# TensorE's hand-over from routing to the expert loop: expert-table register loads, a wait on the row dispatch, and a longer clock-warming burst

A Trainium2 kernel in raw Bass, reviewed for correctness before it was run.

## The reference

~~~python
import numpy as np
import jax
import jax.numpy as jnp
def _softmax(x, axis=-1):
    return jax.nn.softmax(x, axis=axis)
def _gelu(x):
    return jax.nn.gelu(x, approximate=True)
def _silu(x):
    return jax.nn.silu(x)
def _sigmoid(x):
    return jax.nn.sigmoid(x)
def _layernorm(x, axis=-1, eps=1e-05):
    m = jnp.mean(x, axis=axis, keepdims=True)
    v = jnp.var(x, axis=axis, keepdims=True)
    return (x - m) / jnp.sqrt(v + eps)
def _scatter_add(tgt, idx, src, axis=0):
    return tgt.at[idx].add(src)
def _segment_sum(src, seg, n):
    return jax.ops.segment_sum(src, seg, n)
kernel_name = 'mk_flamingo_gated_d1_seqx_r8_ab13e3'
def setup_inputs(seed: int=0):
    np.random.seed(seed)
    _w = jnp.asarray
    def _rec_inputs():
        import jax
        import jax.numpy as jnp
        _rk = jax.random.key(seed)
        x = 0.0002417 + 0.9998 * jax.random.normal(jax.random.fold_in(_rk, 1), (16, 64, 128), jnp.float32)
        _lenS = 64 - jax.random.randint(jax.random.fold_in(_rk, 7), (16,), 0, max(1, 64 // 4) + 1, jnp.int32)
        _lenS2 = 64 - jax.random.randint(jax.random.fold_in(_rk, 8), (16,), 0, max(1, 64 // 4) + 1, jnp.int32)
        _ctx_1024P = jax.random.normal(jax.random.fold_in(_rk, 11), (16, 16, 128), jnp.float32)
        _ctx_1024c = jax.random.dirichlet(jax.random.fold_in(_rk, 511), 0.3 * jnp.ones((16,), jnp.float32), (16, 64))
        _ctx_1024t = jnp.einsum('bsk,bkd->bsd', _ctx_1024c, _ctx_1024P)
        _ctx_1024t = _ctx_1024t * jax.lax.rsqrt(jnp.mean(jnp.square(_ctx_1024t)) + 1e-12) * 0.953939
        ctx_1024 = 7.22013e-05 + 1.00017 * (_ctx_1024t + 0.3 * jax.random.normal(jax.random.fold_in(_rk, 611), (16, 64, 128), jnp.float32))
        _g = jax.random.normal(jax.random.fold_in(_rk, 9001), (2, 1), jnp.float32)
        _g = jnp.sign(_g) * jnp.maximum(jnp.abs(_g), 1.0) + (_g == 0) * 1.0
        g_xattn = _g[0]
        g_ffn = _g[1]
        return (x, ctx_1024, g_xattn, g_ffn)
    x, ctx_1024, g_xattn, g_ffn = _rec_inputs()
    def _L0_xattn_setup():
        import jax, jax.numpy as jnp
        import numpy as np
        D_MODEL = 128
        B, S = (4, 256)
        key = jax.random.key(seed)
        ks = jax.random.split(key, 10)
        s = 1.0 / np.sqrt(D_MODEL)
        return {'k': jax.random.normal(ks[0], (B, S, D_MODEL), jnp.float32), 'v': jax.random.normal(ks[1], (B, S, D_MODEL), jnp.float32), 'q': jax.random.normal(ks[2], (B, S, D_MODEL), jnp.float32), 'Wk': jax.random.normal(ks[3], (D_MODEL, D_MODEL), jnp.float32) * s, 'Wv': jax.random.normal(ks[4], (D_MODEL, D_MODEL), jnp.float32) * s, 'bv': jnp.zeros((D_MODEL,), jnp.float32), 'Wq': jax.random.normal(ks[5], (D_MODEL, D_MODEL), jnp.float32) * s, 'bq': jnp.zeros((D_MODEL,), jnp.float32), 'Wo': jax.random.normal(ks[6], (D_MODEL, D_MODEL), jnp.float32) * s, 'bo': jnp.zeros((D_MODEL,), jnp.float32)}
    _L0_xattn_all = _L0_xattn_setup()
    _L0_xattn_in = {k: v for k, v in _L0_xattn_all.items() if k in ('Wk', 'Wv', 'bv', 'Wq', 'bq', 'Wo', 'bo')}
    del _L0_xattn_all
    def _L0_ffn_setup():
        import jax, jax.numpy as jnp
        import numpy as np
        NUM_EXPERTS = 8
        TOP_K = 2
        key = jax.random.key(seed)
        ks = jax.random.split(key, 6)
        B, S, D, F = (2, 256, 128, 512)
        E = NUM_EXPERTS
        sd = 1.0 / np.sqrt(D)
        sf = 1.0 / np.sqrt(F)
        return {'x': jax.random.normal(ks[0], (B, S, D), dtype=jnp.float32), 'gate_w': jax.random.normal(ks[1], (E, D), dtype=jnp.float32) * sd, 'w1': jax.random.uniform(ks[2], (F, E, D), dtype=jnp.float32, minval=-sd, maxval=sd), 'b1': jax.random.uniform(ks[3], (E, F), dtype=jnp.float32, minval=-sd, maxval=sd), 'w2': jax.random.uniform(ks[4], (D, E, F), dtype=jnp.float32, minval=-sf, maxval=sf), 'b2': jax.random.uniform(ks[5], (E, D), dtype=jnp.float32, minval=-sf, maxval=sf)}
    _L0_ffn_all = _L0_ffn_setup()
    _L0_ffn_in = {k: v for k, v in _L0_ffn_all.items() if k in ('gate_w', 'w1', 'b1', 'w2', 'b2')}
    del _L0_ffn_all
    return {'x': x, 'ctx_1024': ctx_1024, 'g_xattn': g_xattn, 'g_ffn': g_ffn, 'L0_xattn_Wk': _L0_xattn_in['Wk'], 'L0_xattn_Wv': _L0_xattn_in['Wv'], 'L0_xattn_bv': _L0_xattn_in['bv'], 'L0_xattn_Wq': _L0_xattn_in['Wq'], 'L0_xattn_bq': _L0_xattn_in['bq'], 'L0_xattn_Wo': _L0_xattn_in['Wo'], 'L0_xattn_bo': _L0_xattn_in['bo'], 'L0_ffn_gate_w': _L0_ffn_in['gate_w'], 'L0_ffn_w1': _L0_ffn_in['w1'], 'L0_ffn_b1': _L0_ffn_in['b1'], 'L0_ffn_w2': _L0_ffn_in['w2'], 'L0_ffn_b2': _L0_ffn_in['b2']}
def reference(x, ctx_1024, g_xattn, g_ffn, L0_xattn_Wk, L0_xattn_Wv, L0_xattn_bv, L0_xattn_Wq, L0_xattn_bq, L0_xattn_Wo, L0_xattn_bo, L0_ffn_gate_w, L0_ffn_w1, L0_ffn_b1, L0_ffn_w2, L0_ffn_b2):
    import jax
    import jax.numpy as jnp
    def _L0_xattn_ref(k, v, q, Wk, Wv, bv, Wq, bq, Wo, bo):
        import jax, jax.numpy as jnp
        import numpy as np
        D_MODEL = 128
        B, S = (4, 256)
        kp = jnp.einsum('bsd,ed->bse', k, Wk)
        vp = jnp.einsum('bsd,ed->bse', v, Wv) + bv
        qp = jnp.einsum('bsd,ed->bse', q, Wq) + bq
        scale = 1.0 / jnp.sqrt(jnp.float32(kp.shape[-1]))
        scores = jnp.einsum('bqd,bkd->bqk', qp, kp) * scale
        probs = jax.nn.softmax(scores, axis=-1)
        ctx = jnp.einsum('bqk,bkd->bqd', probs, vp)
        return jnp.einsum('bqd,ed->bqe', ctx, Wo) + bo
    def _L0_ffn_ref(x, gate_w, w1, b1, w2, b2):
        import jax, jax.numpy as jnp
        import numpy as np
        NUM_EXPERTS = 8
        TOP_K = 2
        logits = jnp.einsum('bsd,ed->bse', x, gate_w)
        probs = jax.nn.softmax(logits, axis=-1)
        topk_probs, topk_idx = jax.lax.top_k(probs, TOP_K)
        oh = jax.nn.one_hot(topk_idx, NUM_EXPERTS, dtype=x.dtype)
        h = jnp.einsum('bsd,fed,bske->bskf', x, w1, oh)
        h = h + jnp.take(b1, topk_idx, axis=0)
        h = jax.nn.gelu(h)
        y = jnp.einsum('bskf,def,bske->bskd', h, w2, oh)
        y = y + jnp.take(b2, topk_idx, axis=0)
        out = jnp.sum(y * topk_probs[..., None], axis=-2)
        return out
    x = x + jnp.tanh(g_xattn[0]) * _L0_xattn_ref(ctx_1024, ctx_1024, _layernorm(x, axis=-1), L0_xattn_Wk, L0_xattn_Wv, L0_xattn_bv, L0_xattn_Wq, L0_xattn_bq, L0_xattn_Wo, L0_xattn_bo)
    x = x + jnp.tanh(g_ffn[0]) * _L0_ffn_ref(_layernorm(x, axis=-1), L0_ffn_gate_w, L0_ffn_w1, L0_ffn_b1, L0_ffn_w2, L0_ffn_b2)
    return x
_drawn_inputs = setup_inputs
def setup_inputs(seed=0):
    import zlib
    import numpy as np
    out = dict(_drawn_inputs(seed))
    spreads = {'L0_xattn_bv': (0.0, 0.1), 'L0_xattn_bq': (0.0, 0.39), 'L0_xattn_bo': (0.0, 0.1)}
    factors = {'L0_ffn_b1': 7.97, 'L0_ffn_b2': 5.598}
    for name, (base, spread) in spreads.items():
        noise = np.random.default_rng([zlib.crc32(name.encode()), seed]).standard_normal(out[name].shape)
        drawn = base * np.exp(spread * noise) if base else spread * noise
        out[name] = jnp.asarray(drawn.astype(out[name].dtype))
    for name, factor in factors.items():
        out[name] = (out[name] * factor).astype(out[name].dtype)
    return out
~~~

## The kernel before

This version passed the check below.

Parts that the change does not touch are left out, as marked.

~~~python
from contextlib import ExitStack
import concourse.bass as bass
from concourse import mybir
ALU = mybir.AluOpType
ACT = mybir.ActivationFunctionType
AX_X = mybir.AxisListType.X
F32, F16, BF16 = mybir.dt.float32, mybir.dt.float16, mybir.dt.bfloat16
I32, U32 = mybir.dt.int32, mybir.dt.uint32
P = 128
BATCH, SEQ = 16, 64
TOKENS = BATCH * SEQ
TILES = TOKENS // P
SIZES = [2, 2, 2, 2]
GROUPS = len(SIZES)
STARTS = [sum(SIZES[:g]) for g in range(GROUPS + 1)]
PIECES = [(0, 2), (2, 4), (4, 8)]
PARTS = 4
EXPERTS, TOP_K, FF = 8, 2, 512
BLOCKS = FF // P
SLOTS = TOP_K * TOKENS
SLOT_TILE = P
EDGES = TOKENS // SLOT_TILE
REGION = TOKENS + SLOT_TILE
PAD_ROW = EXPERTS * REGION
N_TILES = (SLOTS - EXPERTS) // SLOT_TILE + EXPERTS
CLOCK_START, CLOCK_ROWS = 6, 8
AHEAD = 8
LOADS = 4
LANES = 32
HID_PS, HIDS, XS = 3, 3, 3
LAG = 2
ROW = P + 2
TARGET, GATE = P, P + 1
NO_TARGET = 4 * SLOTS
EPS = 1e-5
WSCALE = 16.0
SCORE_SCALE = float(P) ** -0.5
(NORM_T, COPY_NORM_T, QUERIES, COPY_QUERIES, SCORES, MAXIMUM, EXPONENT, PROBS_T, COPY_PROBS_T, ATTEND, RESIDUAL, RSTD2,
 CENTRE, CENTRED_T, COPY_CENTRED_T, HIGH, ROUTE, CHOOSE, LOW, RANKS, EXP_LOGITS, TWICE, FILL, SEND) = range(24)
W1_HIGH = 24
VALUES, COPY_VALUES, NUMBERS = range(25, 28)
TIMES = [-1.2, -0.2, 2.2, 3.0, 4.0, 5.8, 5.2, 5.0, 7.2, 6.9, 9.2, 9.0,
         10.7, 10.8, 10.9, 11.7, 11.1, 14.4, 14.9, 15.5, 13.6, 15.7, 15.8, 15.9]
OFFSETS = [0, 2.7, 6.0, 8.7]
PART_TIMES = [[7.2, 14.1, 16.1, 23.1], [-12.0, 2.7], [2.3, 6.7], [6]]
ORDER = sorted([(TIMES[step] + OFFSETS[g], step, g) for step in range(24) for g in range(GROUPS)]
               + [(PART_TIMES[k][i], W1_HIGH + k, i) for k in range(len(PART_TIMES)) for i in range(len(PART_TIMES[k]))])
ORDER = [(step, g) for _, step, g in ORDER]
WQ, WK, WV, WOT, GATEW, BQ, BV, BO, GX, GF, B1 = 0, P, 2 * P, 3 * P, 4 * P, 4 * P + 8, 4 * P + 9, 4 * P + 10, 5 * P + 10, 5 * P + 11, 5 * P + 12
WCOLS = B1 + EXPERTS * BLOCKS
def gated_block(nc, x, ctx_t, wpack, b2, w1, w2, out):
    ctx = ExitStack()
    with ctx:
        def sb(name, shape, dt):
            return ctx.enter_context(nc.sbuf_tensor(name, shape, dt))
        def sem(name):
            return ctx.enter_context(nc.semaphore(name))
        rows_dram = nc.dram_tensor("dispatched", [PAD_ROW + SLOT_TILE, ROW], I32, kind="Internal").ap()
        results_dram = nc.dram_tensor("results", [SLOTS, P], F32, kind="Internal").ap()
        ident = sb("ident", [P, P], F32)
        ident16 = sb("ident16", [P, P], F16)
        before = sb("before", [P, P], BF16)
        ones = sb("ones", [P, P], BF16)
        iota_i = sb("iota_i", [P, EXPERTS], I32)
        region_i = sb("region_i", [P, EXPERTS], I32)
        region = sb("region", [P, EXPERTS], F32)
        target = sb("target", [P, TILES, TOP_K], I32)
        pad_rows = sb("pad_rows", [P, ROW], I32)
        pad_from = sb("pad_from", [1, EXPERTS], I32)
        minus_half = sb("minus_half", [P, TILES], F32)
        lane_i = sb("lane_i", [P, 1], I32)
        lane_at = sb("lane_at", [P, 1], F32)
        lane = sb("lane", [P, 1], F32)
        tile_i = sb("tile_i", [P, N_TILES, EXPERTS], I32)
        tile_no = sb("tile_no", [P, N_TILES, EXPERTS], F32)
        edge_i = sb("edge_i", [P, EXPERTS, EDGES], I32)
        edge = sb("edge", [P, EXPERTS, EDGES], F32)
        upto = sb("upto", [P, EXPERTS, EXPERTS], F32)
        x_sb = sb("x_sb", [P, TILES, P], F32)
        ctx_sb = sb("ctx_sb", [P, TOKENS], F32)
        wp = sb("wp", [P, WCOLS], F32)
        b2_in = sb("b2_in", [2 * LANES, P], F32)
        w1_sb = sb("w1_sb", [P, EXPERTS, FF], F32)
        w2_sb = sb("w2_sb", [P, EXPERTS, FF], F32)
        w1_hi = sb("w1_hi", [P, EXPERTS, FF], F16)
        w1_lo = sb("w1_lo", [P, EXPERTS, FF], F16)
        b2_16 = sb("b2_16", [P, P], F16)
        fused = sb("fused", [P, 3 * P + 1], F32)
        tanhs = sb("tanhs", [P, 2], F32)
        gelu_first = sb("gelu_first", [P, 2], F32)
        out_bias = sb("out_bias", [P, P], F32)
        x_bias = sb("x_bias", [P, TILES, P], F32)
        stats = sb("stats", [P, TILES, 6], F32)
        meanvar = sb("meanvar", [P, TILES, 2], F32)
        var_eps = sb("var_eps", [P, TILES], F32)
        rstd = sb("rstd", [P, TILES], F32)
        xn = sb("xn", [P, TILES, P], F32)
        xn_t = sb("xn_t", [P, TOKENS], F32)
        q_t = sb("q_t", [P, TOKENS], F32)
        v_sb = sb("v_sb", [P, TILES, P + 1], F32)
        s_max = sb("s_max", [P, TILES], F32)
        s_sub = sb("s_sub", [P, TILES, SEQ], F32)
        probs = sb("probs", [P, TILES, P], F32)
        p_t = sb("p_t", [P, TOKENS], F32)
        rden = sb("rden", [P, TILES], F32)
        neg_x1 = sb("neg_x1", [P, TILES, P], F32)
        stats2 = sb("stats2", [P, TILES, 6], F32)
        meanvar2 = sb("meanvar2", [P, TILES, 2], F32)
        var_eps2 = sb("var_eps2", [P, TILES], F32)
        rstd2 = sb("rstd2", [P, TILES], F32)
        centred = sb("centred", [P, TILES, P], F32)
        centred_t = sb("centred_t", [P, TOKENS], F32)
        logits = sb("logits", [P, TILES, EXPERTS], F32)
        sorted_l = sb("sorted_l", [P, TILES, EXPERTS], F32)
        index = sb("index", [P, TILES, EXPERTS], U32)
        choice = sb("choice", [P, TILES, TOP_K, EXPERTS], F32)
        chosen = sb("chosen", [P, TILES, EXPERTS], BF16)
        shifted = sb("shifted", [P, TILES, EXPERTS], F32)
        exps = sb("exps", [P, TILES, EXPERTS], F32)
        exp_sum = sb("exp_sum", [P, TILES], F32)
        exp_rec = sb("exp_rec", [P, TILES], F32)
        gate_scale = sb("gate_scale", [P, 1], F32)
        place = sb("place", [P, TILES, EXPERTS], F32)
        place_k = sb("place_k", [P, TILES, TOP_K, EXPERTS], F32)
        slot_f = sb("slot_f", [P, TILES, TOP_K], F32)
        slot = sb("slot", [P, TOP_K * TILES], U32)
        rows = sb("rows", [P, TILES, TOP_K, ROW], I32)
        counts = sb("counts", [P, EXPERTS], F32)
        over = sb("over", [P, EXPERTS, EDGES], F32)
        n_tiles = sb("n_tiles", [P, EXPERTS], F32)
        upto_n = sb("upto_n", [P, EXPERTS, EXPERTS], F32)
        ends = sb("ends", [P, EXPERTS], F32)
        past = sb("past", [P, N_TILES, EXPERTS], F32)
        past_n = sb("past_n", [P, N_TILES, EXPERTS], F32)
        tile_e = sb("tile_e", [P, N_TILES], F32)
        tile_base = sb("tile_base", [P, N_TILES], F32)
        tile_row = sb("tile_row", [P, N_TILES], F32)
        tile_row2 = sb("tile_row2", [P, N_TILES], F32)
        tile_rows = sb("tile_rows", [P, N_TILES], I32)
        tile_experts = sb("tile_experts", [P, N_TILES], I32)
        sel = sb("sel", [P, N_TILES], F16)
        in_rows = sb("in_rows", [P, N_TILES, ROW], I32)
        xs_t = sb("xs_t", [P, XS, 2, SLOT_TILE], F16)
        hid = sb("hid", [P, HIDS, BLOCKS, SLOT_TILE], F32)
        y_sb = sb("y_sb", [P, N_TILES, P], F32)
        row_parts, in_parts = rows[:].bitcast(F16), in_rows[:].bitcast(F16)
        res = sb("res", [P, TILES, TOP_K, P], F32)
        out_sb = sb("out_sb", [P, TILES, P], F32)
        bank = [ctx.enter_context(nc.psum_tensor(f"bank{i}", [P, 512], F32)) for i in range(8)]
        v_bank = [bank[1], bank[5]]
        once = bank[0]
        xnt_bank = bank[4]
        q_bank = bank[7]
        turn = [bank[1], bank[5]]
        probs_bank = [bank[2], bank[6]]
        score = [bank[3], bank[0]]
        LOGIT = max(SIZES) * P
        RANK, COUNT = LOGIT + max(SIZES) * EXPERTS, 0
        xs_ps = [bank[0], bank[4]]
        hid_ps = [bank[1], bank[5], bank[3]]
        y_ps = [bank[2], bank[6]]
        chunks = [slice(2 * i, 2 * i + 2) for i in range(4)]
        POOL_CHUNK = 1
        ld_x, ld_ctx, ld_w = [sem(f"ld_x{i}") for i in range(len(PIECES))], sem("ld_ctx"), sem("ld_w")
        ld_b, ld_w1, ld_w2 = sem("ld_b"), sem("ld_w1"), sem("ld_w2")
        pool_set, ident_ok, probs_zero, consts = sem("pool_set"), sem("ident_ok"), sem("probs_zero"), sem("consts")
        dve_set, ones_ok, pads_set, iotas, eps_added = sem("dve_set"), sem("ones_ok"), sem("pads_set"), sem("iotas"), sem("eps_added")
        zeroed = sem("zeroed")
        fused_ps, fused_ok, tanh_ok = sem("fused_ps"), sem("fused_ok"), sem("tanh_ok")
        bias_ok, xbias_ok = sem("bias_ok"), sem("xbias_ok")
        dve = sem("dve")
        var_ok, rstd_ok, xn_ok = sem("var_ok"), sem("rstd_ok"), sem("xn_ok")
        v_ps, v_ok, v_ones = sem("v_ps"), sem("v_ok"), sem("v_ones")
        xnt_ps, xnt_ok, q_ps, q_ok = sem("xnt_ps"), sem("xnt_ok"), sem("q_ps"), sem("q_ok")
        s_ps, sub_ok, prob_ok = sem("s_ps"), sem("sub_ok"), sem("prob_ok")
        pt_ps, pt_ok, o_ps = sem("pt_ps"), sem("pt_ok"), sem("o_ps")
# ... lines 177 to 180 left out
        group_done = sem("group_done")
        sent, issued = sem("sent"), sem("issued")
        padded, pads_ok, filled = sem("padded"), sem("pads_ok"), sem("filled")
        count_ps, table_ok = sem("count_ps"), sem("table_ok")
        w1hi_ok, w1_ok, b2hi_ok, b2_ok = sem("w1hi_ok"), sem("w1_ok"), sem("b2hi_ok"), sem("b2_ok")
        loaded = [sem(f"loaded{t}") for t in range(N_TILES)]
        xs_in_ps, xs_ok, hid_in_ps, hid_ok = sem("xs_in_ps"), sem("xs_ok"), sem("hid_in_ps"), sem("hid_ok")
        y_in_ps, y_ok = sem("y_in_ps"), sem("y_ok")
# ... lines 189 to 193 left out
        HALF = TILES // 2
# ... lines 195 to 200 left out
        def tokens(g):
            return slice(STARTS[g] * P, STARTS[g + 1] * P)
        def table_values(engine, table, largest, t):
            return nc.values_load_multi_w_load_instructions(
                table[0:1, t:min(t + LOADS, N_TILES)], engines=[engine.engine], min_val=0, max_val=largest,
                skip_runtime_bounds_check_because="VectorE clamps the table to these bounds")[1]
        def pad_experts(queue, a, b):
# ... lines 208 to 214 left out
        def _(sp):
# ... lines 216 to 227 left out
            sp.wait_ge(table_ok, 1)
            first = [at for t in range(0, AHEAD, LOADS) for at in table_values(sp, tile_rows, PAD_ROW, t)]
            sp.wait_ge(sent, 16 * SLOTS // P)
            sp.wait_ge(filled, 16 * EXPERTS)
            sp.wait_ge(padded, 16)
            for t in range(N_TILES):
                if t >= AHEAD and t % LOADS == 0:
                    first = list(first) + list(table_values(sp, tile_rows, PAD_ROW, t))
                sp.dma_start(in_rows[:, t, :], rows_dram[bass.ds(first[t], SLOT_TILE), :]).then_inc(loaded[t], 16)
            sp.wait_ge(scattered, 16 * N_TILES)
            for i, q in enumerate(chunks):
                sp.dma_start(res[:, q, :, :], res_view[:, q, :, :]).then_inc(ld_res[i], 16)
# ... lines 240 to 246 left out
        def send(pool, g):
            pool.wait_ge(row_ok, g + 1)
            pool.wait_ge(twice_ok, g + 1)
            for t in tiles_of(g):
                for k in range(TOP_K):
                    j = TOP_K * t + k
                    pool.indirect_dma_start(rows_dram, bass.IndirectOffsetOnAxis(ap=slot[:, j:j + 1], axis=0),
                                            rows[:, t, k, :], None).then_inc(sent, 16)
        @block.gpsimd
        def _(pool):
# ... lines 257 to 263 left out
            pool.iota(target[:], [[TOP_K * P, TILES], [P, TOP_K]], base=0, channel_multiplier=1).then_inc(iotas, 1)
            pool.iota(tile_i[:], [[1, N_TILES], [0, EXPERTS]], base=0, channel_multiplier=0).then_inc(iotas, 1)
            pool.iota(edge_i[:], [[0, EXPERTS], [SLOT_TILE, EDGES]], base=0, channel_multiplier=0).then_inc(iotas, 1)
            pool.memset(probs[:], 0.0).then_inc(probs_zero, 1)
# ... lines 268 to 305 left out
            pool.engine_nop().then_inc(issued, 1)
            limit = pool.to_reg(SLOTS - 1)
            for t in range(N_TILES):
                pool.wait_ge(y_ok, t + 1)
                pool.indirect_dma_start(results_dram, bass.IndirectOffsetOnAxis(ap=in_rows[:].bitcast(U32)[:, t, TARGET:TARGET + 1], axis=0),
# ... lines 311 to 318 left out
        def _(act):
# ... lines 320 to 403 left out
            act.wait_ge(table_ok, 1)
            experts = [e for t in range(0, N_TILES, LOADS) for e in table_values(act, tile_experts, EXPERTS - 1, t)]
            b1 = wp[:, B1:B1 + EXPERTS * BLOCKS].rearrange("p (e b) -> p e b", b=BLOCKS)
            for t in range(N_TILES):
                if t >= HIDS:
                    act.wait_ge(y_in_ps, t - HIDS + 1)
                act.wait_ge(hid_in_ps, t + 1)
                for b in range(BLOCKS):
                    mm = act.activation(hid[:, t % HIDS, b, :], hid_ps[t % HID_PS][:, b * P:(b + 1) * P], ACT.Gelu_apprx_tanh,
                                        bias=b1[:, bass.ds(experts[t], 1), b:b + 1], scale=1.0 / WSCALE)
                mm.then_inc(hid_ok, 1)
        @block.tensor
        def _(pe):
            def keep_clock(to, times):
                for _ in range(times):
                    pe.matmul(to, ones[:], ones[:, None, :].to_broadcast((P, 4, P)), start=True, stop=True)
            pe.wait_ge(ones_ok, 1)
            keep_clock(v_bank[0][:, :], CLOCK_START)
            pe.wait_ge(ld_w, 16)
            pe.wait_ge(dve_set, 1)
            ps = once
            pe.matmul(ps[:, 0:P], wp[:, WQ:WQ + P], wp[:, WK:WK + P], start=True, stop=True)
            pe.matmul(ps[:, P:2 * P], wp[:, WV:WV + P], wp[:, WOT:WOT + P], start=True, stop=True)
            pe.matmul(ps[:, 2 * P:2 * P + 1], wp[:, WK:WK + P], wp[:, BQ:BQ + 1], start=True, stop=True)
            pe.matmul(ps[:, 2 * P + 1:3 * P + 1], out_bias[:], wp[:, WOT:WOT + P], start=True, stop=True).then_inc(fused_ps, 1)
            def values(h):
                if h == 0:
                    pe.wait_ge(ld_ctx, 16)
                    pe.wait_ge(fused_ok, 1)
                for j in range(HALF):
                    t = h * HALF + j
                    mm = pe.matmul(v_bank[h][:, j * P:(j + 1) * P], ctx_sb[:, t * P:(t + 1) * P], fused[:, P:2 * P],
                                   start=True, stop=True)
                mm.then_inc(v_ps, 1)
            def norm_t(g):
                pe.wait_ge(xn_ok, STARTS[g + 1])
                if g:
                    pe.wait_ge(xnt_ok, g)
                for j in range(SIZES[g]):
                    mm = pe.transpose(xnt_bank[:, j * P:(j + 1) * P], xn[:, STARTS[g] + j, :], ident[:])
                mm.then_inc(xnt_ps, 1)
            def queries(g):
                pe.wait_ge(xnt_ok, g + 1)
                if g == 0:
                    pe.wait_ge(fused_ok, 1)
                if g:
                    pe.wait_ge(q_ok, g)
                pe.matmul(q_bank[:, 0:SIZES[g] * P], fused[:, 0:P], xn_t[:, tokens(g)],
                          start=True, stop=True).then_inc(q_ps, 1)
            def scores(g):
                pe.wait_ge(q_ok, g + 1)
                if g >= 2:
                    pe.wait_ge(var2_ok, g - 1)
                for j in range(SIZES[g]):
                    for h in range(2):
                        at = (STARTS[g] + j) * P + h * SEQ
                        mm = pe.matmul(score[g % 2][h * SEQ:(h + 1) * SEQ, j * SEQ:(j + 1) * SEQ],
                                       q_t[:, at:at + SEQ], ctx_sb[:, at:at + SEQ],
                                       start=True, stop=True)
                mm.then_inc(s_ps, 1)
            def probs_t(g):
                pe.wait_ge(prob_ok, 2 * (g + 1))
                if g >= 2:
                    pe.wait_ge(pt_ok, g - 1)
                for j in range(SIZES[g]):
                    mm = pe.transpose(probs_bank[g % 2][:, j * P:(j + 1) * P], probs[:, STARTS[g] + j, :], ident[:])
                mm.then_inc(pt_ps, 1)
            def attend(g):
                pe.wait_ge(pt_ok, g + 1)
                if g == 0:
                    pe.wait_ge(v_ones, 1)
                if g < 2:
                    pe.wait_ge(v_ok, g + 1)
                for j in range(SIZES[g]):
                    mm = pe.matmul(score[g % 2][:, j * (P + 1):(j + 1) * (P + 1)], p_t[:, (STARTS[g] + j) * P:(STARTS[g] + j + 1) * P],
                                   v_sb[:, STARTS[g] + j, :], start=True, stop=True)
                mm.then_inc(o_ps, 1)
            def centred_turn(g):
                pe.wait_ge(centred_ok, g + 1)
                if g >= 2:
                    pe.wait_ge(group_done, g - 1)
                for j in range(SIZES[g]):
                    mm = pe.transpose(turn[g % 2][:, j * P:(j + 1) * P], centred[:, STARTS[g] + j, :], ident[:])
                mm.then_inc(ct_ps, 1)
            def route(g):
                pe.wait_ge(ct_ok, g + 1)
                for j in range(SIZES[g]):
                    at = LOGIT + j * EXPERTS
                    mm = pe.matmul(turn[g % 2][:, at:at + EXPERTS], centred_t[:, (STARTS[g] + j) * P:(STARTS[g] + j + 1) * P],
                                   wp[:, GATEW:GATEW + EXPERTS], start=True, stop=True)
                mm.then_inc(logit_ps, 1)
            def ranks(g):
                pe.wait_ge(chosen_ok, g + 1)
                if g == 0:
                    pe.wait_ge(consts, 1)
                for j in range(SIZES[g]):
                    t = STARTS[g] + j
                    at = RANK + j * EXPERTS
                    mm = pe.matmul(turn[g % 2][:, at:at + EXPERTS], before[:], chosen[:, t, :], start=True, stop=t == 0)
                    for u in range(t):
                        mm = pe.matmul(turn[g % 2][:, at:at + EXPERTS], ones[:], chosen[:, u, :], start=False, stop=u == t - 1)
                mm.then_inc(rank_ps, 1)
            pe.wait_ge(ident_ok, 1)
            for step, g in ORDER:
                if step == VALUES:
                    values(g)
                elif step == NORM_T:
                    norm_t(g)
                elif step == QUERIES:
                    queries(g)
                elif step == SCORES:
                    scores(g)
                elif step == PROBS_T:
                    probs_t(g)
                elif step == ATTEND:
                    attend(g)
                elif step == CENTRED_T:
                    centred_turn(g)
                elif step == ROUTE:
                    route(g)
                elif step == RANKS:
                    ranks(g)
            for t in range(TILES):
                mm = pe.matmul(xnt_bank[:, COUNT:COUNT + EXPERTS], ones[:], chosen[:, t, :],
                               start=t == 0, stop=t == TILES - 1)
            mm.then_inc(count_ps, 1)
            def turn_rows(t):
                pe.wait_ge(loaded[t], 16)
                to = xs_ps[t % 2][:, :].bitcast(F16)
                for c in range(2):
                    mm = pe.transpose(to[:, c * P:(c + 1) * P], in_parts[:, t, c * P:(c + 1) * P], ident16[:])
                mm.then_inc(xs_in_ps, 1)
            def hidden(t, e):
                pe.wait_ge(xs_ok, t + 1)
                hi, lo = xs_t[:, t % XS, 0, :], xs_t[:, t % XS, 1, :]
                if HID_PS <= t < LAG + HID_PS - 1:
                    pe.wait_ge(hid_ok, t - HID_PS + 1)
                for b in range(BLOCKS):
                    to = hid_ps[t % HID_PS][:, b * P:(b + 1) * P]
                    f = slice(b * P, (b + 1) * P)
                    pe.matmul(to, w1_hi[:, bass.ds(e, 1), f], hi, start=True, stop=False)
                    pe.matmul(to, w1_hi[:, bass.ds(e, 1), f], lo, start=False, stop=False)
                    mm = pe.matmul(to, w1_lo[:, bass.ds(e, 1), f], hi, start=False, stop=True)
                mm.then_inc(hid_in_ps, 1)
            def output(t, e):
                if t >= 2:
                    pe.wait_ge(y_ok, t - 1)
                to = y_ps[t % 2][:, 0:P]
                pe.matmul(to, sel[:, t:t + 1].to_broadcast((P, P)), b2_16[:], start=True, stop=False)
                pe.wait_ge(hid_ok, t + 1)
                for b in range(BLOCKS):
                    mm = pe.matmul(to, hid[:, t % HIDS, b, :], w2_sb[:, bass.ds(e, 1), b * P:(b + 1) * P], start=False, stop=b == BLOCKS - 1)
                mm.then_inc(y_in_ps, 1)
            pe.wait_ge(row_ok, GROUPS)
            pe.wait_ge(table_ok, 1)
            keep_clock(y_ps[0][:, :], CLOCK_ROWS)
            experts = [e for t in range(0, N_TILES, LOADS) for e in table_values(pe, tile_experts, EXPERTS - 1, t)]
            for t in range(LAG):
                turn_rows(t)
            pe.wait_ge(w1_ok, PARTS)
            for t in range(N_TILES + LAG):
                if t < N_TILES:
                    hidden(t, experts[t])
                if t + LAG < N_TILES:
                    turn_rows(t + LAG)
                if t == LAG:
                    pe.wait_ge(ld_w2, 16)
                    pe.wait_ge(b2_ok, 1)
                if t >= LAG:
                    output(t - LAG, experts[t - LAG])
        @block.vector
        def _(v):
            done = 0
            def then(instruction):
                nonlocal done
                instruction.then_inc(dve, 1)
                done += 1
                return done
            v.memset(b2_in[:], 0.0).then_inc(zeroed, 1)
            v.memset(ones[:], 1.0).then_inc(ones_ok, 1)
            v.memset(v_sb[:, :, P:P + 1], 1.0).then_inc(v_ones, 1)
            v.wait_ge(ld_w, 16)
            v.tensor_copy(out_bias[:], wp[:, BV:BV + 1].to_broadcast((P, P))).then_inc(dve_set, 1)
            def normalise(i):
                v.wait_ge(rstd_ok, i + 1)
                for t in range(*PIECES[i]):
                    v.tensor_scalar(xn[:, t, :], x_sb[:, t, :], meanvar[:, t, 0:1], rstd[:, t:t + 1],
                                    ALU.subtract, ALU.mult).then_inc(xn_ok, 1)
            for i, (a, b) in enumerate(PIECES):
                tiles = range(a, b)
                v.wait_ge(ld_x[i], 16)
                for t in tiles:
                    n = then(v.bn_stats(stats[:, t, :], x_sb[:, t, :]))
                v.wait_ge(dve, n)
                for t in tiles:
                    m = v.bn_aggr(meanvar[:, t, :], stats[:, t, :])
                m.then_inc(var_ok, 1)
                if i:
                    normalise(i - 1)
            v.wait_ge(fused_ok, 1)
            n = then(v.tensor_tensor(out_bias[:], fused[:, 2 * P + 1:3 * P + 1], wp[:, BO:BO + P], ALU.add))
            v.wait_ge(dve, n)
            v.wait_ge(tanh_ok, 1)
            then(v.tensor_copy(gate_scale[:], tanhs[:, 1:2]))
            v.tensor_scalar(out_bias[:], out_bias[:], tanhs[:, 0:1], None, ALU.mult).then_inc(bias_ok, 1)
            normalise(len(PIECES) - 1)
            def bias_low():
                v.wait_ge(b2hi_ok, 1)
                low = slice(LANES, 2 * LANES)
                v.scalar_tensor_tensor(b2_16[low, :], b2_in[low, :], WSCALE, b2_16[low, :], ALU.mult, ALU.subtract).then_inc(b2_ok, 1)
            def numbers():
                v.wait_ge(iotas, 6)
                n = then(v.tensor_scalar(lane_at[:], lane_i[:], LANES - 0.5, -float(LANES), ALU.is_gt, ALU.mult))
                then(v.tensor_copy(region[:], region_i[:]))
                then(v.tensor_copy(tile_no[:], tile_i[:]))
                then(v.tensor_copy(edge[:], edge_i[:]))
                then(v.tensor_copy(rows[:, :, :, TARGET], target[:]))
                v.wait_ge(dve, n)
                n = then(v.tensor_tensor(lane[:, 0:1], lane_at[:], lane_i[:], ALU.add))
                v.wait_ge(dve, n)
            def score_max(g):
                s = score[g % 2][:, 0:SIZES[g] * SEQ].rearrange("p (j s) -> p j s", j=SIZES[g])
                v.wait_ge(s_ps, g + 1)
                n = then(v.tensor_reduce(s_max[:, group(g)], s, AX_X, ALU.max))
                v.wait_ge(dve, n)
                v.tensor_tensor(s_sub[:, group(g), :], s, s_max[:, group(g), None].to_broadcast((P, SIZES[g], SEQ)),
                                ALU.subtract).then_inc(sub_ok, 1)
            def residual(g):
                attended = score[g % 2][:, 0:SIZES[g] * (P + 1)].rearrange("p (j c) -> p j c", j=SIZES[g])
                v.wait_ge(o_ps, g + 1)
                n = then(v.reciprocal(rden[:, group(g)], attended[:, :, P]))
                v.wait_ge(dve, n)
                v.wait_ge(xbias_ok, 1)
                for j in range(SIZES[g]):
                    t = STARTS[g] + j
                    n = then(v.scalar_tensor_tensor(neg_x1[:, t, :], attended[:, j, 0:P], rden[:, t:t + 1],
                                                    x_bias[:, t, :], ALU.mult, ALU.add))
                v.wait_ge(dve, n)
                for t in tiles_of(g):
                    n = then(v.bn_stats(stats2[:, t, :], neg_x1[:, t, :]))
                v.wait_ge(dve, n)
                for t in tiles_of(g):
                    m = v.bn_aggr(meanvar2[:, t, :], stats2[:, t, :])
                m.then_inc(var2_ok, 1)
            def choose(g):
                v.wait_ge(logit_ps, g + 1)
                v.wait_ge(rstd2_ok, g + 1)
                n = then(v.tensor_tensor(logits[:, group(g), :], turn[g % 2][:, LOGIT:LOGIT + SIZES[g] * EXPERTS].rearrange(
                    "p (j e) -> p j e", j=SIZES[g]), rstd2[:, group(g), None].to_broadcast((P, SIZES[g], EXPERTS)), ALU.mult))
                v.wait_ge(dve, n)
                for t in tiles_of(g):
                    n = then(v.max(sorted_l[:, t, :], logits[:, t, :]))
                v.wait_ge(dve, n)
                for t in tiles_of(g):
                    n = then(v.max_index(index[:, t, :], sorted_l[:, t, :], logits[:, t, :]))
                v.tensor_tensor(shifted[:, group(g), :], sorted_l[:, group(g), :],
                                sorted_l[:, group(g), 0:1].to_broadcast((P, SIZES[g], EXPERTS)), ALU.subtract).then_inc(shift_ok, 1)
                v.wait_ge(dve, n)
                n = then(v.tensor_tensor(choice[:, group(g), :, :], iota_i[:, None, None, :].to_broadcast((P, SIZES[g], TOP_K, EXPERTS)),
                                         index[:, group(g), 0:TOP_K, None].to_broadcast((P, SIZES[g], TOP_K, EXPERTS)), ALU.is_equal))
                v.wait_ge(dve, n)
                v.tensor_tensor(chosen[:, group(g), :], choice[:, group(g), 0, :], choice[:, group(g), 1, :],
                                ALU.add).then_inc(chosen_ok, 1)
            def low_parts(g):
                for t in tiles_of(g):
                    v.wait_ge(hi_ok, t + 1)
                    m = v.scalar_tensor_tensor(row_parts[:, t, 0, P:2 * P], centred[:, t, :], rstd2[:, t:t + 1],
                                               row_parts[:, t, 0, 0:P], ALU.mult, ALU.subtract)
                m.then_inc(lo_ok, 1)
            def fill_rows_of(g):
                v.wait_ge(exps_ok, g + 1)
                n = then(v.tensor_reduce(exp_sum[:, group(g)], exps[:, group(g), :], AX_X, ALU.add))
                v.wait_ge(dve, n)
                n = then(v.reciprocal(exp_rec[:, group(g)], exp_sum[:, group(g)]))
                v.wait_ge(dve, n)
                then(v.scalar_tensor_tensor(rows[:].bitcast(F32)[:, group(g), :, GATE], exps[:, group(g), 0:TOP_K], gate_scale[:, 0:1],
                                            exp_rec[:, group(g), None].to_broadcast((P, SIZES[g], TOP_K)), ALU.mult, ALU.mult))
                v.wait_ge(rank_ps, g + 1)
                v.tensor_tensor(place[:, group(g), :], turn[g % 2][:, RANK:RANK + SIZES[g] * EXPERTS].rearrange("p (j e) -> p j e", j=SIZES[g]),
                                region[:, None, :].to_broadcast((P, SIZES[g], EXPERTS)), ALU.add).then_inc(group_done, 1)
                v.wait_ge(group_done, g + 1)
                n = then(v.tensor_tensor(place_k[:, group(g), :, :], choice[:, group(g), :, :],
                                         place[:, group(g), None, :].to_broadcast((P, SIZES[g], TOP_K, EXPERTS)), ALU.mult))
                v.wait_ge(dve, n)
                n = then(v.tensor_reduce(slot_f[:, group(g), :], place_k[:, group(g), :, :], AX_X, ALU.add))
                v.wait_ge(dve, n)
                v.tensor_copy(slot[:, TOP_K * STARTS[g]:TOP_K * STARTS[g + 1]],
                              slot_f[:, group(g), :].rearrange("p t k -> p (t k)")).then_inc(row_ok, 1)
            def weights_lo(to, at, hi, hi_made, made_lo, i):
                q = experts_of(i)
                v.wait_ge(hi_made, i + 1)
                v.scalar_tensor_tensor(to[:, q, :], at[:, q, :], WSCALE, hi[:, q, :], ALU.mult, ALU.subtract).then_inc(made_lo, 1)
            for step, g in ORDER:
                if step == NUMBERS:
                    numbers()
                elif step == MAXIMUM:
                    score_max(g)
                elif step == RESIDUAL:
                    residual(g)
                elif step == CHOOSE:
                    choose(g)
                elif step == LOW:
                    low_parts(g)
                elif step == FILL:
                    fill_rows_of(g)
            v.wait_ge(count_ps, 1)
            n = then(v.tensor_copy(counts[:], xnt_bank[:, COUNT:COUNT + EXPERTS]))
# ... lines 711 to 719 left out
            v.wait_ge(dve, n)
            n = then(v.tensor_tensor(past[:], tile_no[:], ends[:, None, :].to_broadcast((P, N_TILES, EXPERTS)), ALU.is_ge))
            v.wait_ge(dve, n)
            then(v.tensor_reduce(tile_e[:], past[:], AX_X, ALU.add))
            n = then(v.tensor_tensor(past_n[:], past[:], n_tiles[:, None, :].to_broadcast((P, N_TILES, EXPERTS)), ALU.mult))
            v.wait_ge(dve, n)
            n = then(v.tensor_reduce(tile_base[:], past_n[:], AX_X, ALU.add))
            v.wait_ge(dve, n)
            then(v.tensor_scalar(sel[:], tile_e[:], lane[:, 0:1], 1.0 / WSCALE, ALU.is_equal, ALU.mult))
            then(v.tensor_scalar(tile_experts[:], tile_e[:], float(EXPERTS - 1), None, ALU.min))
            n = then(v.tensor_tensor(tile_row[:], tile_no[:, :, 0], tile_base[:], ALU.subtract))
            v.wait_ge(dve, n)
# ... lines 732 to 744 left out
            def gated(t):
                v.wait_ge(y_in_ps, t + 1)
                v.tensor_scalar(y_sb[:, t, :], y_ps[t % 2][:, 0:P], in_rows[:].bitcast(F32)[:, t, GATE:GATE + 1], None,
                                ALU.mult).then_inc(y_ok, 1)
            for t in range(N_TILES + LAG):
                if t == 0:
                    for u in range(LAG):
                        copy_rows(u)
                    bias_low()
                if t + LAG < N_TILES:
                    copy_rows(t + LAG)
                if t >= LAG:
# ... lines 757 to 763 left out
def kernel(**inputs):
# ... lines 765 to 783 left out
    args = [nc.dram_tensor(name, value.shape, mybir.dt.from_np(value.dtype), kind="ExternalInput").ap()
            for name, value in arrays.items()]
    out = nc.dram_tensor("out", (TOKENS, P), F32, kind="ExternalOutput").ap()
# ... lines 787 to 790 left out
~~~

## The change

The change tries to have TensorE's clock warm when the expert matmuls begin. It loads the expert table into registers first, then holds TensorE until the dispatch of routed rows is nearly finished, two scatters before the end. It then runs twelve dummy matmuls instead of eight, so that the burst spans the remaining scatters and the first row loads rather than ending early and leaving the array idle.

~~~diff
--- before.py
+++ after.py
@@ -22,9 +22,9 @@
 EDGES = TOKENS // SLOT_TILE
 REGION = TOKENS + SLOT_TILE
 PAD_ROW = EXPERTS * REGION
 N_TILES = (SLOTS - EXPERTS) // SLOT_TILE + EXPERTS
-CLOCK_START, CLOCK_ROWS = 6, 8
+CLOCK_START, CLOCK_ROWS = 6, 12
 AHEAD = 8
 LOADS = 4
 LANES = 32
 HID_PS, HIDS, XS = 3, 3, 3
@@ -555,10 +555,11 @@
                     mm = pe.matmul(to, hid[:, t % HIDS, b, :], w2_sb[:, bass.ds(e, 1), b * P:(b + 1) * P], start=False, stop=b == BLOCKS - 1)
                 mm.then_inc(y_in_ps, 1)
             pe.wait_ge(row_ok, GROUPS)
             pe.wait_ge(table_ok, 1)
+            experts = [e for t in range(0, N_TILES, LOADS) for e in table_values(pe, tile_experts, EXPERTS - 1, t)]
+            pe.wait_ge(sent, 16 * (SLOTS // P - 2))
             keep_clock(y_ps[0][:, :], CLOCK_ROWS)
-            experts = [e for t in range(0, N_TILES, LOADS) for e in table_values(pe, tile_experts, EXPERTS - 1, t)]
             for t in range(LAG):
                 turn_rows(t)
             pe.wait_ge(w1_ok, PARTS)
             for t in range(N_TILES + LAG):
~~~

## The check

The check is the build for the chip, then a run in the instruction-level simulator with its race detector on. The run must end, and the outputs must be finite and agree with the reference within bounds. The ways it can end:

A. it passes
B. a data race: two accesses to the same memory (SBUF, PSUM or DRAM) that nothing orders, a PSUM bank conflict among them
C. a semaphore race: a wait that different increments can meet, or an increment or clear that is not ordered with a wait and can change what the wait sees
D. deadlock or hang: instructions wait on each other for ever, whether the build finds the cycle, the simulator stops, or the run times out
E. NaN or inf turns up in an output or on the way
F. wrong values: finite, but they differ from the reference by more than the check allows
G. a read of memory that was never written or still holds another tile's data, or an access out of bounds
H. the build refuses the kernel: no space, an operand or instruction that the hardware rules do not allow, or a check of the builder such as low-precision accumulation
I. the chip stops the program with an error

## The review, before the run

**Deadlock.** TensorE now also waits at `pe.wait_ge(sent, 16 * (SLOTS // P - 2))`. `SLOTS` is 2048, so `SLOTS // P` is 16 and the threshold is 224. The increments come from `send`: four groups, two tiles each, `TOP_K` = 2, so 16 indirect DMAs of 16 each, 256 in all. The threshold is reachable.

`send` waits for `row_ok` and `twice_ok`. TensorE has already passed `pe.wait_ge(row_ok, GROUPS)`. The row copies behind `twice_ok` come from route-phase work whose TensorE inputs are issued before this point. TensorE's next wait, `loaded[t]`, already depends on SP passing `sp.wait_ge(sent, 16 * SLOTS // P)`, which is the stricter 256. The new wait therefore closes no cycle.

**PSUM bank of the burst.** `keep_clock(y_ps[0][:, :], CLOCK_ROWS)` writes all 512 columns of bank 2. The earlier use of that bank is `probs_bank[0]`, last written by `probs_t(2)`. Its evacuation is awaited by `attend(2)` through `pt_ok` ≥ 3, earlier on TensorE. The next writer is `output(0)`, on the same engine with `start=True`. Going from 8 to 12 matmuls changes nothing here. Each one is 512 fp32 columns, one bank, with `start=True, stop=True`.

**Register loads.** `table_values(pe, tile_experts, ...)` moves ahead of the burst but stays behind `pe.wait_ge(table_ok, 1)`. `N_TILES` is 23, so six loads read 23 entries, as before. The registers are used only in `hidden` and `output`.

**Data behind `sent`.** TensorE reads neither `rows` nor `rows_dram`. SP's gather still waits for the full 256, `filled` and `padded`, and `turn_rows` waits for `loaded[t]`. No value read by TensorE depends on the partial count. Numerics are unchanged: the burst's result is overwritten before it is read, and the operand `ones` is set.

**The semaphore `sent` itself.** This is the place that deserves the least trust. All 16 scatters share it. `send` issues them without waiting for earlier ones; the visible waits between groups are on `row_ok` and `twice_ok`, not on completions. Several can be in flight together, certainly the four of one group.

The Trainium skill's page on DMA says that DMAs of one queue do not complete in order, and that an intermediate count on a semaphore shared by in-flight DMAs does not say which have landed. A count of 224 can thus be met without the last two scatters, or without other ones, or with partial completions of several. The old wait for 256 needs every increment and has only one meaning. The new wait has many.

The rest of the kernel avoids this form wherever it can be seen. `loaded` has one semaphore per tile, `ld_x` one per piece and `ld_res` one per chunk. The shared DMA semaphores `filled`, `scattered` and `sent` are awaited only at their totals. Intermediate counts appear on compute semaphores such as `dve` and `xn_ok`, where one engine increments in order.

The wait is used only for timing, so no memory race or wrong value follows from it. A detector that checks semaphores as well as memory can still reject a wait whose satisfying increments are not determined. The remaining doubt is whether the detector treats scatters of a single GpSimd queue as ordered, in which case the version passes.

**Build.** There are no new tensors, semaphores or operand forms. Waiting on `sent` from a second engine is ordinary, and nothing visible clears it.

Chances: A 24%, B 2%, C 69%, D 2%, E 0.5%, F 0.5%, G 0.5%, H 1%, I 0.5%.

Forecast: C

## The result

The version failed with a semaphore race.

~~~text
SemaphoreRace: PE (I-1610) waits for semaphore $155 sent >= 224, which can be met by Pool (I-338) (incremented it to 16), Pool (I-341) (incremented it to 32), Pool (I-344) (incremented it to 48), Pool (I-347) (incremented it to 64), Pool (I-356) (incremented it to 80), Pool (I-359) (incremented it to 96), Pool (I-362) (incremented it to 112), Pool (I-365) (incremented it to 128), Pool (I-370) (incremented it to 144), Pool (I-373) (incremented it to 160), Pool (I-376) (incremented it to 176), Pool (I-379) (incremented it to 192), Pool (I-384) (incremented it to 208), Pool (I-387) (incremented it to 224) and also by Pool (I-344) (incremented it to 48), Pool (I-347) (incremented it to 64), Pool (I-356) (incremented it to 80), Pool (I-359) (incremented it to 96), Pool (I-362) (incremented it to 112), Pool (I-365) (incremented it to 128), Pool (I-370) (incremented it to 144), Pool (I-373) (incremented it to 160), Pool (I-376) (incremented it to 176), Pool (I-379) (incremented it to 192), Pool (I-384) (incremented it to 208), Pool (I-387) (incremented it to 224), Pool (I-390) (incremented it to 240), Pool (I-393) (incremented it to 256): on hardware the wait may pass after either.
~~~

## The repair

A later version passed the same check. Against the failing version:

~~~diff
--- before.py
+++ after.py
@@ -17,19 +17,19 @@
 PARTS = 4
 EXPERTS, TOP_K, FF = 8, 2, 512
 BLOCKS = FF // P
 SLOTS = TOP_K * TOKENS
 SLOT_TILE = P
 EDGES = TOKENS // SLOT_TILE
 REGION = TOKENS + SLOT_TILE
 PAD_ROW = EXPERTS * REGION
 N_TILES = (SLOTS - EXPERTS) // SLOT_TILE + EXPERTS
-CLOCK_START, CLOCK_ROWS = 6, 12
+CLOCK_START, CLOCK_ROWS = 6, 10
 AHEAD = 8
 LOADS = 4
 LANES = 32
 HID_PS, HIDS, XS = 3, 3, 3
 LAG = 2
 ROW = P + 2
 TARGET, GATE = P, P + 1
 NO_TARGET = 4 * SLOTS
 EPS = 1e-5
@@ -551,19 +551,19 @@
                 to = y_ps[t % 2][:, 0:P]
                 pe.matmul(to, sel[:, t:t + 1].to_broadcast((P, P)), b2_16[:], start=True, stop=False)
                 pe.wait_ge(hid_ok, t + 1)
                 for b in range(BLOCKS):
                     mm = pe.matmul(to, hid[:, t % HIDS, b, :], w2_sb[:, bass.ds(e, 1), b * P:(b + 1) * P], start=False, stop=b == BLOCKS - 1)
                 mm.then_inc(y_in_ps, 1)
             pe.wait_ge(row_ok, GROUPS)
             pe.wait_ge(table_ok, 1)
             experts = [e for t in range(0, N_TILES, LOADS) for e in table_values(pe, tile_experts, EXPERTS - 1, t)]
-            pe.wait_ge(sent, 16 * (SLOTS // P - 2))
+            pe.wait_ge(issued, 1)
             keep_clock(y_ps[0][:, :], CLOCK_ROWS)
             for t in range(LAG):
                 turn_rows(t)
             pe.wait_ge(w1_ok, PARTS)
             for t in range(N_TILES + LAG):
                 if t < N_TILES:
                     hidden(t, experts[t])
                 if t + LAG < N_TILES:
                     turn_rows(t + LAG)
~~~

## Which parts matter

Each of these was run through the same check:

- only the part of the repair at lines 26 to 26 (from `CLOCK_START, CLOCK_ROWS = 6, 12`) of the failing version: failed with a semaphore race, as before
- only the part of the repair at lines 560 to 560 (from `pe.wait_ge(sent, 16 * (SLOTS // P - 2))`) of the failing version: passed the check

## Why

The fault is the new TensorE wait, `pe.wait_ge(sent, 16 * (SLOTS // P - 2))`. With `SLOTS` = 2048 and `P` = 128, `SLOTS // P` is 16, so the threshold is 16 × 14 = 224.

The increments come from `send`. Four groups of two tiles, with `TOP_K` = 2, issue 16 indirect DMAs, and each carries `.then_inc(sent, 16)`. The total is 256. Inside its loops `send` waits on nothing, and the waits at its head are on `row_ok` and `twice_ok`, not on earlier scatters. Nothing printed makes one scatter wait for the completion of another.

A count of 224 can therefore be met by different sets of 14 of the 16 scatters. The tool message gives two such sets. The first is the 14 from I-338 to I-387, counting 16 to 224, which leaves out the last two, I-390 and I-393. The second is the 14 from I-344 to I-393, which leaves out the first two, I-338 and I-341. Both sets sum to 224, so the wait does not name which scatters have finished. The second set also shows that the detector does not take the completion order of one Pool queue for granted.

SP's wait on the same semaphore, `sp.wait_ge(sent, 16 * SLOTS // P)`, is for 256. All 16 increments are needed to meet it, so it has one meaning, and the earlier version that contained it passed.

The repair replaces the wait with `pe.wait_ge(issued, 1)`. The printed increment is `pool.engine_nop().then_inc(issued, 1)`, which stands on Pool before the results loop. One increment of 1 is the only printed way to meet a wait for 1, and the check reported no race on it. The meaning changes: the new wait marks a point in Pool's program and does not count completed scatters. That suits a wait that only places a warming burst. The completion guarantee for data stays with SP's wait for 256.

The runs of parts decide which lines matter. The wait line alone passed. The `CLOCK_ROWS` line alone, 12 to 10, failed with the same kind of race, so the burst length has nothing to do with it. The move of the `table_values` line ahead of the burst remains in the repaired version, which passes, so the move is not at fault either.

The evidence does not show where the calls to `send` stand relative to the `engine_nop`, because those Pool lines are left out. Nothing shows whether either wait keeps the array's clock warm. Waiting on TensorE for the full 256 should also have a single meaning, but that was not run.

## On a chip

Wrong values are not expected on a chip: the wait only delays TensorE's program from the dummy matmuls into `y_ps[0]` onward, while the dispatched rows are guarded by SP's wait for 256 and by `loaded[t]`, so only timing would vary. This rests on the code. The Trainium skill's page "DMA: Bandwidth & Descriptors" supports the ambiguity itself, since it says that an intermediate semaphore value does not tell which bytes have landed; a kernel that read rows behind such a wait could read stale data.

## The review in hindsight

The review forecast the right letter and named the right line. The deciding step was to set the threshold of 224 against the total of 256 and then ask which scatters must have finished, instead of stopping once the threshold was seen to be reachable. It also separated the semaphore question from the data question: no value depends on the wait, yet the wait can still be rejected.

It left one doubt open, whether the detector treats scatters of one GpSimd queue as ordered. The message closes it, because its second set omits I-338 and I-341, the two scatters it lists first.

One supporting remark went further than the printed code. It said that `filled` and `scattered` are awaited only at their totals, but the lines that increment them are left out, so only the total of `sent` could be counted. The forecast did not depend on that.

## What to carry to other kernels

When a wait is added on a semaphore that several DMAs increment, compare its threshold with the total of all increments that can have been issued by then. Where nothing makes one DMA wait for the completion of another, a threshold below that total can be met by different subsets, even when all the DMAs come from one queue, and the check rejected such a wait here although it served only timing. Consider waiting for the full total, giving each in-flight transfer its own semaphore, or, where only a point in another engine's program is wanted, waiting on a single increment placed at that point; that last form does not say that DMAs issued before the point have landed, so it must not guard their data.
